# Attention value stage: weight spreads, tap products and pairwise sums moved to one tap order across the four engines

A Trainium2 kernel in raw Bass, reviewed for correctness before it was run.

## The reference

~~~python
import numpy as np
import jax
import jax.numpy as jnp
def _softmax(x, axis=-1):
    return jax.nn.softmax(x, axis=axis)
def _gelu(x):
    return jax.nn.gelu(x, approximate=True)
def _silu(x):
    return jax.nn.silu(x)
def _sigmoid(x):
    return jax.nn.sigmoid(x)
def _layernorm(x, axis=-1, eps=1e-05):
    m = jnp.mean(x, axis=axis, keepdims=True)
    v = jnp.var(x, axis=axis, keepdims=True)
    return (x - m) / jnp.sqrt(v + eps)
def _scatter_add(tgt, idx, src, axis=0):
    return tgt.at[idx].add(src)
def _segment_sum(src, seg, n):
    return jax.ops.segment_sum(src, seg, n)
kernel_name = 'mk_conv_preact_d2_conv_nchw256_r4_45886f'
def setup_inputs(seed: int=0):
    np.random.seed(seed)
    _w = jnp.asarray
    def _rec_inputs():
        import jax
        import jax.numpy as jnp
        _gk = jax.random.key(seed)
        x = 7.22e-05 + 1 * jax.random.normal(jax.random.fold_in(_gk, 1), (8, 64, 16, 16), jnp.float32)
        return x
    x = _rec_inputs()
    def _L0_conv_setup():
        import jax, jax.numpy as jnp
        from jax import lax
        import numpy as np
        NUM_HEADS = 8
        KW = 3
        def _avgpool3(x):
            s = lax.reduce_window(x, 0.0, lax.add, (1, 1, KW, KW), (1, 1, 1, 1), ((0, 0), (0, 0), (1, 1), (1, 1)))
            return s / (KW * KW)
        def _unfold3(y):
            B, h, w, C = y.shape
            yp = jnp.pad(y, ((0, 0), (1, 1), (1, 1), (0, 0)))
            return jnp.stack([yp[:, i:i + h, j:j + w, :] for i in range(KW) for j in range(KW)], axis=3)
        key = jax.random.key(seed)
        ks = jax.random.split(key, 9)
        B, C, H, W = (8, 64, 16, 16)
        sd = 0.02
        return {'x': jax.random.normal(ks[0], (B, C, H, W), jnp.float32), 'W_qkv': jax.random.normal(ks[1], (4 * C, C), jnp.float32) * sd, 'b_qkv': jnp.zeros((4 * C,), jnp.float32), 'W1': jax.random.normal(ks[2], (C // 2, C), jnp.float32) * sd, 'b1': jnp.zeros((C // 2,), jnp.float32), 'W2': jax.random.normal(ks[3], (C, C // 2), jnp.float32) * sd, 'b2': jnp.zeros((C,), jnp.float32), 'Wp': jax.random.normal(ks[4], (C, C), jnp.float32) * sd, 'bp': jnp.zeros((C,), jnp.float32)}
    _L0_conv_all = _L0_conv_setup()
    _L0_conv_in = {k: v for k, v in _L0_conv_all.items() if k in ('W_qkv', 'b_qkv', 'W1', 'b1', 'W2', 'b2', 'Wp', 'bp')}
    del _L0_conv_all
    def _L1_conv_setup():
        import jax, jax.numpy as jnp
        import numpy as np
        DG, K, PAD = (4, 3, 1)
        K2 = K * K
        def _mdcn(x, offset, mask, weight):
            B, C, H, W = x.shape
            Cg = C // DG
            off = offset.reshape(B, DG, K2, 2, H, W)
            dy, dx = (off[:, :, :, 0], off[:, :, :, 1])
            m = mask.reshape(B, DG, K2, H, W)
            ki = jnp.repeat(jnp.arange(K), K)
            kj = jnp.tile(jnp.arange(K), K)
            hh = jnp.arange(H, dtype=x.dtype)
            ww = jnp.arange(W, dtype=x.dtype)
            py = hh[None, None, None, :, None] - PAD + ki[None, None, :, None, None] + dy
            px = ww[None, None, None, None, :] - PAD + kj[None, None, :, None, None] + dx
            y0 = jnp.floor(py)
            x0 = jnp.floor(px)
            wy = py - y0
            wx = px - x0
            y0i = y0.astype(jnp.int32)
            x0i = x0.astype(jnp.int32)
            xf = x.reshape(B, DG, Cg, H * W)
            def gather(yi, xi):
                valid = ((yi >= 0) & (yi < H) & (xi >= 0) & (xi < W)).astype(x.dtype)
                idx = jnp.clip(yi, 0, H - 1) * W + jnp.clip(xi, 0, W - 1)
                g = jnp.take_along_axis(xf, idx.reshape(B, DG, 1, K2 * H * W), axis=3)
                return g.reshape(B, DG, Cg, K2, H, W) * valid[:, :, None]
            v = gather(y0i, x0i) * ((1 - wy) * (1 - wx))[:, :, None] + gather(y0i, x0i + 1) * ((1 - wy) * wx)[:, :, None] + gather(y0i + 1, x0i) * (wy * (1 - wx))[:, :, None] + gather(y0i + 1, x0i + 1) * (wy * wx)[:, :, None]
            v = v * m[:, :, None]
            wr = weight.reshape(-1, DG, Cg, K2)
            return jnp.einsum('ogck,bgckhw->bohw', wr, v)
        key = jax.random.key(seed)
        k1, k2, k3, k4 = jax.random.split(key, 4)
        B, C, H, W, O = (2, 64, 50, 50, 64)
        x = jax.random.normal(k1, (B, C, H, W), jnp.float32)
        w_om = jax.random.normal(k2, (DG * 3 * K2, C, K, K), jnp.float32) * 0.01
        b_om = jax.random.normal(k3, (DG * 3 * K2,), jnp.float32) * 0.1
        w_dcn = jax.random.normal(k4, (O, C, K, K), jnp.float32) * (1.0 / np.sqrt(C * K2))
        return {'x': x, 'w_om': w_om, 'b_om': b_om, 'w_dcn': w_dcn}
    _L1_conv_all = _L1_conv_setup()
    _L1_conv_in = {k: v for k, v in _L1_conv_all.items() if k in ('w_om', 'b_om', 'w_dcn')}
    del _L1_conv_all
    return {'x': x, 'L0_conv_W_qkv': _L0_conv_in['W_qkv'], 'L0_conv_b_qkv': _L0_conv_in['b_qkv'], 'L0_conv_W1': _L0_conv_in['W1'], 'L0_conv_b1': _L0_conv_in['b1'], 'L0_conv_W2': _L0_conv_in['W2'], 'L0_conv_b2': _L0_conv_in['b2'], 'L0_conv_Wp': _L0_conv_in['Wp'], 'L0_conv_bp': _L0_conv_in['bp'], 'L1_conv_w_om': _L1_conv_in['w_om'], 'L1_conv_b_om': _L1_conv_in['b_om'], 'L1_conv_w_dcn': _L1_conv_in['w_dcn']}
def reference(x, L0_conv_W_qkv, L0_conv_b_qkv, L0_conv_W1, L0_conv_b1, L0_conv_W2, L0_conv_b2, L0_conv_Wp, L0_conv_bp, L1_conv_w_om, L1_conv_b_om, L1_conv_w_dcn):
    import jax
    import jax.numpy as jnp
    def _L0_conv_ref(x, W_qkv, b_qkv, W1, b1, W2, b2, Wp, bp):
        import jax, jax.numpy as jnp
        from jax import lax
        import numpy as np
        NUM_HEADS = 8
        KW = 3
        def _avgpool3(x):
            s = lax.reduce_window(x, 0.0, lax.add, (1, 1, KW, KW), (1, 1, 1, 1), ((0, 0), (0, 0), (1, 1), (1, 1)))
            return s / (KW * KW)
        def _unfold3(y):
            B, h, w, C = y.shape
            yp = jnp.pad(y, ((0, 0), (1, 1), (1, 1), (0, 0)))
            return jnp.stack([yp[:, i:i + h, j:j + w, :] for i in range(KW) for j in range(KW)], axis=3)
        B, C, H, W = x.shape
        nH = NUM_HEADS
        hd = C // nH
        scale = hd ** (-0.5)
        y = _avgpool3(x).transpose(0, 2, 3, 1)
        qkv = y @ W_qkv.T + b_qkv
        qkv = qkv.reshape(B, H, W, C, 4)
        q, k, v, chans = (qkv[..., 0], qkv[..., 1], qkv[..., 2], qkv[..., 3])
        g = jax.nn.sigmoid(jax.nn.relu(chans @ W1.T + b1) @ W2.T + b2)
        qh = q.reshape(B, H, W, nH, hd)
        kp = _unfold3(k).reshape(B, H, W, KW * KW, nH, hd)
        vp = _unfold3(v).reshape(B, H, W, KW * KW, nH, hd)
        attn = jnp.einsum('bhwnd,bhwknd->bhwnk', qh, kp) * scale
        attn = jax.nn.softmax(attn, axis=-1)
        out = jnp.einsum('bhwnk,bhwknd->bhwnd', attn, vp).reshape(B, H, W, C)
        out = out * g + out
        out = out @ Wp.T + bp
        return out.transpose(0, 3, 1, 2)
    def _L1_conv_ref(x, w_om, b_om, w_dcn):
        import jax, jax.numpy as jnp
        import numpy as np
        DG, K, PAD = (4, 3, 1)
        K2 = K * K
        def _mdcn(x, offset, mask, weight):
            B, C, H, W = x.shape
            Cg = C // DG
            off = offset.reshape(B, DG, K2, 2, H, W)
            dy, dx = (off[:, :, :, 0], off[:, :, :, 1])
            m = mask.reshape(B, DG, K2, H, W)
            ki = jnp.repeat(jnp.arange(K), K)
            kj = jnp.tile(jnp.arange(K), K)
            hh = jnp.arange(H, dtype=x.dtype)
            ww = jnp.arange(W, dtype=x.dtype)
            py = hh[None, None, None, :, None] - PAD + ki[None, None, :, None, None] + dy
            px = ww[None, None, None, None, :] - PAD + kj[None, None, :, None, None] + dx
            y0 = jnp.floor(py)
            x0 = jnp.floor(px)
            wy = py - y0
            wx = px - x0
            y0i = y0.astype(jnp.int32)
            x0i = x0.astype(jnp.int32)
            xf = x.reshape(B, DG, Cg, H * W)
            def gather(yi, xi):
                valid = ((yi >= 0) & (yi < H) & (xi >= 0) & (xi < W)).astype(x.dtype)
                idx = jnp.clip(yi, 0, H - 1) * W + jnp.clip(xi, 0, W - 1)
                g = jnp.take_along_axis(xf, idx.reshape(B, DG, 1, K2 * H * W), axis=3)
                return g.reshape(B, DG, Cg, K2, H, W) * valid[:, :, None]
            v = gather(y0i, x0i) * ((1 - wy) * (1 - wx))[:, :, None] + gather(y0i, x0i + 1) * ((1 - wy) * wx)[:, :, None] + gather(y0i + 1, x0i) * (wy * (1 - wx))[:, :, None] + gather(y0i + 1, x0i + 1) * (wy * wx)[:, :, None]
            v = v * m[:, :, None]
            wr = weight.reshape(-1, DG, Cg, K2)
            return jnp.einsum('ogck,bgckhw->bohw', wr, v)
        om = jax.lax.conv_general_dilated(x, w_om, (1, 1), ((PAD, PAD), (PAD, PAD)), dimension_numbers=('NCHW', 'OIHW', 'NCHW')) + b_om[None, :, None, None]
        o1, o2, mask = jnp.split(om, 3, axis=1)
        offset = jnp.concatenate([o1, o2], axis=1)
        mask = jax.nn.sigmoid(mask)
        return jax.nn.relu(_mdcn(x, offset, mask, w_dcn))
    def _gn(v, G=32, eps=1e-05):
        B_, C_, H_, W_ = v.shape
        g = v.reshape(B_, G, C_ // G, H_, W_)
        m = jnp.mean(g, axis=(2, 3, 4), keepdims=True)
        s = jnp.var(g, axis=(2, 3, 4), keepdims=True)
        return ((g - m) / jnp.sqrt(s + eps)).reshape(v.shape)
    def _ln_c(v, eps=1e-06):
        m = jnp.mean(v, axis=1, keepdims=True)
        s = jnp.var(v, axis=1, keepdims=True)
        return (v - m) / jnp.sqrt(s + eps)
    def _ln_t(v, eps=1e-05):
        m = jnp.mean(v, axis=-1, keepdims=True)
        s = jnp.var(v, axis=-1, keepdims=True)
        return (v - m) / jnp.sqrt(s + eps)
    def _to_tokens(v):
        B_, C_, H_, W_ = v.shape
        return v.reshape(B_, C_, H_ * W_).transpose(0, 2, 1)
    def _from_tokens(t, like):
        B_, C_, H_, W_ = like.shape
        return t.transpose(0, 2, 1).reshape(B_, C_, H_, W_)
    x = x + _L0_conv_ref(_gn(x), L0_conv_W_qkv, L0_conv_b_qkv, L0_conv_W1, L0_conv_b1, L0_conv_W2, L0_conv_b2, L0_conv_Wp, L0_conv_bp)
    x = x + _L1_conv_ref(_gn(x), L1_conv_w_om, L1_conv_b_om, L1_conv_w_dcn)
    return x
_drawn_inputs = setup_inputs
def setup_inputs(seed=0):
    import zlib
    import numpy as np
    out = dict(_drawn_inputs(seed))
    spreads = {'L0_conv_b_qkv': (0.0, 0.301),
     'L0_conv_b1': (0.0, 2.0),
     'L0_conv_b2': (0.0, 2.0),
     'L0_conv_bp': (0.0, 0.1)}
    factors = {'L0_conv_W_qkv': 6.861, 'L0_conv_W1': 64.0, 'L0_conv_W2': 64.0}
    for name, (base, spread) in spreads.items():
        noise = np.random.default_rng([zlib.crc32(name.encode()), seed]).standard_normal(out[name].shape)
        drawn = base * np.exp(spread * noise) if base else spread * noise
        out[name] = jnp.asarray(drawn.astype(out[name].dtype))
    for name, factor in factors.items():
        out[name] = (out[name] * factor).astype(out[name].dtype)
    return out
~~~

## The kernel before

This version passed the check below.

Parts that the change does not touch are left out, as marked.

~~~python
import concourse.bass as bass
from concourse import mybir
from contextlib import ExitStack
B, C, H, W = 8, 64, 16, 16
HW = H * W
HALVES = 2
J = B // HALVES
P = HALVES * C
N = J * HW
ALL = B * HW
TAPS = 9
PH, PW = H + 2, W + 2
HEADS, HD = 8, 8
SCALE = float(HD) ** -0.5
EPS = 1e-5
GC = 2
DG = 4
CG = C // DG
PAIRS = (TAPS + 1) // 2
OM = 3 * DG * TAPS
ND = DG * TAPS
STACK = 3 * ND
STRIP = 2
STRIPS = H // STRIP
WROWS = P // W
REACH = 2
ROWS = STRIP + 2 * REACH
QUARTERS = ROWS // 2
SHIFTS = 7
CENTER = SHIFTS // 2
FIRST_ROW = -(1 + REACH) - ROWS * CENTER
SROWS = H + 2 * (1 + REACH)
TROWS = ROWS * (SHIFTS - 1) + SROWS
BANK = 512
HF = HW // 2
CHUNKS = 3
TC = TAPS // CHUNKS
CONV = [0, 1, 2, 3]
TAPSTEPS = 6
POOL_TAPS = 3
STEPS = TAPS
T = B * STEPS
WIDE = QUARTERS * HW
RING = 12
UNITS = T // 2
HX = 6
LEAD = 3
SIDE = STRIPS // 2
SP = STRIP * W
DX = DG * W
INNER = [(j, odd, m) for j in range(J) for odd in range(2) for m in range(1, 10 - odd)]
EDGE = [(j, odd, m) for j in range(J) for odd, m in ((0, 0), (0, 10), (1, 0), (1, 9))]
PAIRROWS = INNER + EDGE
SLOT = {w: n for n, w in enumerate(PAIRROWS)}
GROUPS = {True: len(INNER) // 4, False: len(PAIRROWS) // 4}
YW, YP = [HW, 2 * HW, 2 * HW], [0, 1, 3]
MSLOT = 3 * BANK + 3 * HW
MASKS = [{4: (0, 0), 5: (0, 1), 6: (0, 2), 8: (0, 3)}, {0: (0, 4), 2: (0, 5), 6: (1, 0), 8: (1, 1)},
         {0: (1, 2), 2: (1, 3), 6: (1, 4), 8: (1, 5)}, {0: (2, 0), 2: (2, 1), 6: (2, 2), 8: (2, 3)},
         {0: (2, 4), 2: (2, 5), 6: (3, 0), 8: (3, 1)}, {0: (3, 2), 2: (3, 3), 6: (3, 4), 8: (3, 5)}, {}, {}]
PIECES = [(0, 0, HW), (0, HW, BANK), (1, 0, BANK), (2, 0, BANK), (3, 0, BANK)]
PIECE_OF = {0: 0, 1: 1, 2: 2, 4: 3, 6: 4}
CONV_BANK = [4, 0, 6, 6, 4]
EARLY = 3
PAIRS_AT = {(0, m): (EARLY + m, 4) for m in range(6)} | {
    (1, 2): (9, 6), (1, 3): (10, 6), (1, 4): (11, 4), (1, 5): (12, 4),
    (2, 2): (13, 6), (2, 3): (14, 6), (2, 4): (15, 4), (2, 5): (16, 4)}
PARTS_AT = {(0, m + 1): (2, m) for m in range(5)} | {(1, m + 2): (3, m) for m in range(5)} | {(4, m): (4, m) for m in range(5)}
STAGE_AT = {(0, 0): 1, (0, 2): 2, (0, 7): 3}
LAST_CONV = 3
FAR = 5
CHUNK, VALS, SLICES = 3, 3, 6
SEL_Y = {1: 0, 3: 1, 7: 2}
BLOCKS = {6: (0, 0), 7: (0, 1), 8: (1, 0)}
LATE = {0: (1, 1), 1: (2, 0), 2: (2, 1)}
FINAL = 5
# ... lines 77 to 89 left out
def bass_local_attention_then_deformable_conv(nc, x, cf, wom, sel16, rows16, out):
    fp32, bf16, fp16 = mybir.dt.float32, mybir.dt.bfloat16, mybir.dt.float16
    i32, u16 = mybir.dt.int32, mybir.dt.uint16
    ALU = mybir.AluOpType
    ACT = mybir.ActivationFunctionType
    AX = mybir.AxisListType
    KEPT = [("gnp", P), ("gnd", P), ("ident", P), ("wfin", PAIRS * C), ("fold", C), ("bias", 8), ("table", 5)]
    ATTENTION = [("wqkv", 4 * P), ("w1", P), ("w2", P), ("wp", P), ("headsum", 2 * 32)]
    with ExitStack() as ctx:
        def sb(name, shape, dt=fp32):
            return ctx.enter_context(nc.sbuf_tensor(name, shape, dt))
        def sem(name):
            return ctx.enter_context(nc.semaphore(name))
# ... lines 103 to 132 left out
        PAD = J * PH * PW
# ... lines 134 to 148 left out
        ATT = [("pooled", N), ("q", N), ("chans", N), ("hidden", N), ("img", PAD), ("kpad", PAD), ("hsum", J * PH * W),
# ... lines 150 to 155 left out
        INSIDE = (SROWS - 2 * STRIP) * DX
# ... lines 157 to 170 left out
        ps = ctx.enter_context(nc.psum_tensor("ps", [P, 8 * BANK], fp32))
# ... lines 172 to 175 left out
        def padded(t):
            return t[:, :].rearrange("p (j r c) -> p j r c", j=J, r=PH)
        def shifted(t, tap):
            return padded(t)[:, :, tap // 3:tap // 3 + H, tap % 3:tap % 3 + W]
        def halfimages(ap, c):
            return grid(ap)[:, 2 * c:2 * c + 2]
        def grid(ap):
            return ap.rearrange("p (j r c) -> p j r c", j=J, r=H)
        def group_mask(rows):
# ... lines 185 to 206 left out
        def mask_of(i, part):
            c, side_ = divmod(i, 2)
            at = c % 2 * MSLOT
            if part < 2:
                m = masks[:, at:at + 3 * BANK].rearrange("p (k i n) -> p k i n", k=3, i=2)[:, :, side_, part * HF:(part + 1) * HF]
            else:
                m = masks[:, at + 3 * BANK:at + MSLOT].rearrange("p (k i n) -> p k i n", k=3, i=2)[:, :, side_]
            return m.rearrange("p k (s n) -> p s k n", n=SP)
        s_x = [sem("s_x0"), sem("s_x1")]
        s_cst, s_wom, s_sel, s_rows = sem("s_cst"), sem("s_wom"), sem("s_sel"), sem("s_rows")
        s_zero = sem("s_zero")
        s_bn = sem("s_bn")
        s_kept, s_bcast, s_byd, s_selxd, s_own = sem("s_kept"), sem("s_bcast"), sem("s_byd"), sem("s_selxd"), sem("s_own")
        s_perm, s_wtap, s_wzero, s_wfin = sem("s_perm"), sem("s_wtap"), sem("s_wzero"), sem("s_wfin")
        s_stats, s_pair, s_eps, s_rstd = sem("s_stats"), sem("s_pair"), sem("s_eps"), sem("s_rstd")
        s_pool, s_qkv, s_qps, s_ev, s_chans = (sem(n) for n in ("s_pool", "s_qkv", "s_qps", "s_ev", "s_chans"))
        s_up, s_hid, s_down, s_tanh, s_gate = (sem(n) for n in ("s_up", "s_hid", "s_down", "s_tanh", "s_gate"))
        s_prod, s_prodpool, s_log, s_dlog, s_exp, s_hi, s_lo = (sem(n) for n in (
            "s_prod", "s_prodpool", "s_log", "s_dlog", "s_exp", "s_hi", "s_lo"))
        s_hib = sem("s_hib")
        s_stacked, s_den, s_recip, s_rhi, s_rlo = (sem(n) for n in ("s_stacked", "s_den", "s_recip", "s_rhi", "s_rlo"))
        s_pb, s_pv, s_pbcopy, s_pvpool, s_pvsum, s_att, s_attn, s_proj = (sem(n) for n in (
            "s_pb", "s_pv", "s_pbcopy", "s_pvpool", "s_pvsum", "s_att", "s_attn", "s_proj"))
        s_dve = sem("s_dve")
        s_x2, s_x2seq = sem("s_x2"), sem("s_x2seq")
        s_tall, s_dup0, s_dup1 = sem("s_tall"), sem("s_dup0"), sem("s_dup1")
        s_conv, s_omraw, s_om, s_parts = (sem(n) for n in ("s_conv", "s_omraw", "s_om", "s_parts"))
        s_stack = {k: [sem(f"s_{k}stack{n}") for n in range(len(PIECES))] for k in "xym"}
        s_amaxed = sem("s_amaxed")
        s_amax, s_amaxT, s_choice = sem("s_amax"), sem("s_amaxT"), sem("s_choice")
        s_byrows = sem("s_byrows")
        s_staged, s_ybias, s_shiftbias = sem("s_staged"), sem("s_ybias"), sem("s_shiftbias")
        s_tr, s_xsa, s_xsd = sem("s_tr"), sem("s_xsa"), sem("s_xsd")
        s_mb, s_mask = sem("s_mb"), sem("s_mask")
        s_sely, s_absy, s_hiy, s_uy, s_loy = (sem(n) for n in ("s_sely", "s_absy", "s_hiy", "s_uy", "s_loy"))
# ... lines 242 to 247 left out
        PER = {s_selx: UNITS, s_absx: UNITS, s_hatx: UNITS, s_by: T, s_mult: T, s_chunk: CHUNK * B, s_vals: VALS * B, s_fin: B,
# ... lines 249 to 251 left out
        FEWER = {s_tr: 4, s_xsa: 2, s_xsd: 2}
        def reach(eng, signal, n, it):
            if not isinstance(it, int):
                eng.wait_ge(signal, it * PER[signal] - FEWER.get(signal, 0) + n)
            elif n > 0:
                eng.wait_ge(signal, n)
        def settled(eng, it):
            if not isinstance(it, int):
                eng.sem_inc(s_settled, 1)
        QKV = [(0, 0), (1, 0), (3, 0), (0, 1), (1, 1), (2, 0), (3, 1), (2, 1)]
        QKV_BANK = [6, 4, 3, 7, 5, 4, 6, 5]
        Q_OUT, K_OUT, V_OUT, CHANS_OUT = [1, 3], [2, 4], 7, [5, 8]
        RECIP = TAPS
        BORDER = [2, 0, 3, 1, 4, 5, 6, 7, RECIP, 8]
        PB = [4, 0, 6]
        PV = {t: n + 1 for n, t in enumerate(t for t in BORDER if t > 1)}
        block = ctx.enter_context(nc.Block())
        @block.sync
        def _(sp):
            for c in range(2):
                sp.dma_start(xin[:, c * BANK:(c + 1) * BANK], x[:, c * BANK:(c + 1) * BANK]).then_inc(s_x[c], 16)
            sp.dma_start(bcast[:, 2 * DG * P:], sel16["bcast"][:, 3 * DG * P:]).then_inc(s_bcast, 16)
            sp.dma_start(womt[:, :], wom).then_inc(s_wom, 16)
            sp.dma_start(selx[:, :].bitcast(u16), sel16["selx"]).then_inc(s_selxd, 16)
            sp.dma_start(bcast[:, 0:2 * DG * P], sel16["bcast"][:, DG * P:3 * DG * P]).then_inc(s_byd, 16)
            sp.dma_start(sely[:, :].bitcast(u16), sel16["sely"]).then_inc(s_sel, 16)
            for k in range(3):
                for a in range(2):
# ... lines 280 to 283 left out
            for k in "xym":
                sp.dma_start(stack[k][STACK:STACK + 2, :].bitcast(u16), rows16["x" if k == "x" else "y"]).then_inc(s_rows, 16)
            sp.wait_ge(s_x2, 2)
            for h in range(HALVES):
                sp.dma_start(x2seq[:, :].rearrange("c (j h n) -> c j h n", j=J, h=HALVES)[:, :, h, :],
                             images(x2)[h * C:(h + 1) * C]).then_inc(s_x2seq, 16)
            for p, piece in enumerate(PIECES):
                for i in range(3):
                    sp.wait_ge(s_parts, 3 * p + i + 1)
# ... lines 293 to 312 left out
        def _(pool):
            nc.gpsimd.memset(img[:, :], 0.0).then_inc(s_zero, 1)
            nc.gpsimd.memset(hsum[:, :], 0.0).then_inc(s_zero, 1)
            nc.gpsimd.memset(minushalf[:, :], -0.5).then_inc(s_zero, 1)
            nc.gpsimd.memset(kpad[:, :], 0.0).then_inc(s_zero, 1)
            nc.gpsimd.memset(vpad[:, :], 0.0).then_inc(s_zero, 1)
            nc.gpsimd.memset(wb[:, :], 0.0).then_inc(s_wzero, 1)
            nc.gpsimd.memset(dup[0], 0.0).then_inc(s_zero, 1)
            nc.gpsimd.memset(dup[1], 0.0).then_inc(s_zero, 1)
            pool.wait_ge(s_zero, 7)
            pool.wait_ge(s_eps, 1)
            nc.gpsimd.tensor_tensor(rstd[:, :], vareps[:, :], minushalf[:, :], ALU.pow).then_inc(s_rstd, 1)
            pool.wait_ge(s_kept, 16)
            nc.gpsimd.tensor_tensor(cross[:, :], ident[:, 0:C], ident[:, C:P], ALU.add).then_inc(s_stacked, 1)
            for c in range(2):
                pool.wait_ge(s_ev, K_OUT[c])
                for t in range(TAPS - POOL_TAPS, TAPS):
                    nc.gpsimd.tensor_tensor(halfimages(prod[:, t * N:(t + 1) * N], c), halfimages(q[:, :], c),
                                            shifted(kpad, t)[:, 2 * c:2 * c + 2], ALU.mult).then_inc(s_prodpool, 1)
            nc.gpsimd.memset(tall[:, :], 0.0).then_inc(s_zero, 1)
            pool.wait_ge(s_bcast, 16)
            nc.gpsimd.tensor_tensor(bcast[:, 2 * DG * P:(2 * DG + J) * P], bcast[:, 2 * DG * P:(2 * DG + J) * P],
                                    bcast[:, (2 * DG + J) * P:], ALU.add).then_inc(s_stacked, 1)
            pool.wait_ge(s_stacked, 2)
            for k in range(CHUNKS):
                pool.wait_ge(s_exp, k + 1)
                cols = slice(k * TC * HF, (k + 1) * TC * HF)
                nc.gpsimd.tensor_copy(halves[1][C:P, cols], dlog[C:P, cols]).then_inc(s_hib, 1)
            pool.wait_ge(s_hib, CHUNKS)
            pool.wait_ge(s_ev, V_OUT)
            for t in range(2):
                pool.wait_ge(s_pbcopy, t + 1)
                nc.gpsimd.tensor_tensor(grid(prod[:, t * N:(t + 1) * N]), grid(prod[:, t * N:(t + 1) * N]),
                                        shifted(vpad, t), ALU.mult).then_inc(s_pvpool, 1)
            pool.wait_ge(s_pvpool, 2)
            nc.gpsimd.tensor_tensor(prod[:, 0:N], prod[:, 0:N], prod[:, N:2 * N], ALU.add).then_inc(s_pvpool, 1)
            pool.wait_ge(s_pv, PV[7])
            nc.gpsimd.tensor_tensor(prod[:, 6 * N:7 * N], prod[:, 6 * N:7 * N], prod[:, 7 * N:8 * N],
                                    ALU.add).then_inc(s_pvpool, 1)
            pool.wait_ge(s_byd, 16)
            for a in range(2):
                src = bcast[:, 0:2 * DG * P].rearrange("p (d a r x) -> p a r d x", d=DG, a=2, r=WROWS)[:, a, 0:ROWS]
                dst = by_rows[:, a * QUARTERS * P:(a + 1) * QUARTERS * P].rearrange("p (r d x) -> p r d x", r=ROWS, d=DG)
                nc.gpsimd.tensor_copy(dst, src).then_inc(s_byrows, 1)
            pool.wait_ge(s_eps, 2)
            nc.gpsimd.tensor_tensor(rstd[:, :], vareps[:, :], minushalf[:, :], ALU.pow).then_inc(s_rstd, 1)
            for i in range(3):
                pool.wait_ge(s_parts, i + 1)
                pool.dma_start(*sent("x", PIECES[0], i)).then_inc(s_stack["x"][0], 16)
            def stage(j, shift):
                rows = images(tall)[:, j, bass.ds(shift * (ROWS * W), SROWS * W)].rearrange("p (r x) -> p r x", r=SROWS)
                nc.gpsimd.tensor_tensor(staged_image(j), rows.unsqueeze(2).to_broadcast([P, SROWS, DG, W]), group_mask(SROWS),
                                        ALU.mult).then_inc(s_staged, 1)
            def low_y(i, e, it):
                k, w = 3 * i + e, YW[e]
                d = disty[C:P, k % 2 * BANK:k % 2 * BANK + w]
                hi = haty[i % 2][C:P, YP[e] * HW:YP[e] * HW + w]
                reach(pool, s_hiy, k + 1, it)
                settled(pool, it)
                nc.gpsimd.tensor_scalar(d, d, 1.0, 0.0, ALU.min, ALU.max).then_inc(s_uy, 1)
                reach(pool, s_uy, 2 * k - 1, it)
                settled(pool, it)
                nc.gpsimd.tensor_scalar(d, d, -1.0, 1.0, ALU.add, ALU.mult).then_inc(s_uy, 1)
                reach(pool, s_uy, 2 * k, it)
                if k == 1:
                    reach(pool, s_loy, 1, it)
                nc.gpsimd.tensor_tensor(hi, d, hi, ALU.add).then_inc(s_loy, 1)
            def sampling(it):
                for e in range(1, 3):
# ... lines 382 to 386 left out
            sampling(0)
            pool.wait_ge(s_choice, 1)
            passes = pool.value_load(choice[0:1, 0:1], min_val=1, max_val=SHIFTS)
            with pool.If(passes > 1):
                with pool.Fori(1, passes) as it:
                    pool.wait_ge(s_acc, it * B)
                    shift = nc.s_assert_within((it - 1) + it // (CENTER + 1), 0, SHIFTS - 1)
                    for j in range(J):
# ... lines 395 to 397 left out
        def _(act):
# ... lines 399 to 410 left out
            wb3 = wb[:, :].rearrange("p (k h o) -> p k h o", k=3, h=2)
            nc.scalar.copy(wa3[lower, 0:3:2], straight[lower, 0:2]).then_inc(s_wfin, 1)
            nc.scalar.copy(wa3[lower, 1], swapped[lower, 0]).then_inc(s_wfin, 1)
            nc.scalar.copy(wa3[upper, 0:3:2], straight[upper, 1:3]).then_inc(s_wfin, 1)
            nc.scalar.copy(wa3[upper, 1], swapped[upper, 2]).then_inc(s_wfin, 1)
            nc.scalar.copy(wb3[lower, 0:3:2, 0], straight[lower, 3:5]).then_inc(s_wfin, 1)
            nc.scalar.copy(wb3[lower, 1, 0], swapped[lower, 3]).then_inc(s_wfin, 1)
            nc.scalar.copy(wb3[upper, 0:3:2, 1], swapped[upper, 3:5]).then_inc(s_wfin, 1)
            nc.scalar.copy(wb3[upper, 1, 1], straight[upper, 3]).then_inc(s_wfin, 1)
            def out_of_q(c):
                act.wait_ge(s_qkv, 3 * c + 1)
                nc.scalar.activation(bank(6 + c), bank(6 + c), ACT.Identity, bias=bias[:, 0:1],
                                     scale=1.0 / TAPS).then_inc(s_qps, 1)
                act.wait_ge(s_qps, c + 1)
                nc.scalar.copy(q[:, c * BANK:(c + 1) * BANK], bank(6 + c)).then_inc(s_ev, 1)
                out_of_qkv(3 * c + 1)
            def out_of_qkv(n):
                t, c = QKV[n]
                dst = {1: shifted(kpad, 4)[:, 2 * c:2 * c + 2], 2: shifted(vpad, 4)[:, 2 * c:2 * c + 2],
                       3: halfimages(chans[:, :], c)}[t]
                act.wait_ge(s_qkv, n + 1)
                nc.scalar.activation(dst, bank(QKV_BANK[n]).rearrange("p (j r c) -> p j r c", j=2, r=H), ACT.Identity,
                                     bias=bias[:, t:t + 1], scale=1.0 / TAPS).then_inc(s_ev, 1)
            for c in range(2):
                out_of_q(c)
            for n in (2, 5):
                out_of_qkv(n)
            for k in range(CHUNKS):
                act.wait_ge(s_dlog, k + 1)
                cols = slice(k * TC * HF, (k + 1) * TC * HF)
                nc.scalar.activation(dlog[:, cols], dlog[:, cols], ACT.Exp, scale=SCALE).then_inc(s_exp, 1)
                act.wait_ge(s_exp, k + 1)
                nc.scalar.copy(halves[0][0:C, cols], dlog[0:C, cols]).then_inc(s_hi, 1)
                if k == 0:
                    out_of_qkv(7)
            out_of_qkv(6)
            for c in range(2):
                act.wait_ge(s_up, c + 1)
                nc.scalar.activation(hidden[:, c * BANK:(c + 1) * BANK], bank(3 - c), ACT.Relu,
                                     bias=bias[:, 4:5]).then_inc(s_hid, 1)
            def spread_out(n):
                pos = BORDER.index(n)
                act.wait_ge(s_pb, pos + 1)
                nc.scalar.copy(prod[:, n * N:(n + 1) * N], bank(PB[pos % 3], 2)).then_inc(s_pbcopy, 1)
            spread_out(0)
            act.wait_ge(s_chans, 2)
            for c in range(2):
                act.wait_ge(s_down, c + 1)
                nc.scalar.activation(gate[:, c * BANK:(c + 1) * BANK], bank(3 - c), ACT.Tanh, bias=b2half[:, :],
                                     scale=0.5).then_inc(s_tanh, 1)
            spread_out(1)
            for c in range(2):
                act.wait_ge(s_tanh, c + 1)
                nc.scalar.activation(gate[:, c * BANK:(c + 1) * BANK], gate[:, c * BANK:(c + 1) * BANK], ACT.Identity,
                                     bias=threehalf[:, :], scale=0.5).then_inc(s_gate, 1)
            act.wait_ge(s_recip, 1)
            for c in range(2):
                high, _ = parts_at(c)
                nc.scalar.copy(halves[c][high, TAPS * HF:], den[high]).then_inc(s_rhi, 1)
            def second_half():
                act.wait_ge(s_tall, J)
                act.wait_ge(s_zero, 7)
                source = images(tall)[C:P, :, -FIRST_ROW * W:(-FIRST_ROW + H) * W].rearrange("p j (r c) -> p j r c", r=H)
                nc.scalar.copy(shifted(dup[1], 4)[0:C], source).then_inc(s_dup1, 1)
                nc.scalar.copy(shifted(dup[1], 3)[C:P], source).then_inc(s_dup1, 1)
            def offsets(p):
                n, lo, hi = PIECES[p]
# ... lines 478 to 482 left out
            def window_out(g, it, src):
                reach(act, s_tr, g + 1, it)
                nc.scalar.copy(xs[:, g * BANK:(g + 1) * BANK], bank(src)).then_inc(s_xsa, 1)
            def mask_out(c, k, it):
                reach(act, s_mb, SLICES * c + k + 1, it)
                if c >= 2:
                    reach(act, s_vals, VALS * 2 * (c - 1) - (1 if k < 3 else 0), it)
                nc.scalar.copy(mask_slice(c, k), bank(7)[:, 0:BANK if k < 3 else HW]).then_inc(s_mask, 1)
            def distance_y(i, e, it):
                k, w = 3 * i + e, YW[e]
# ... lines 493 to 554 left out
        def _(dve):
# ... lines 556 to 567 left out
            def norm(src, n):
# ... lines 569 to 572 left out
                link(nc.vector.tensor_tensor(gap2[:, :], gap, gap, ALU.mult))
                nc.vector.scalar_tensor_tensor(vareps[:, :], gap2[:, :], EPS, var, ALU.add, ALU.add).then_inc(s_eps, 1)
                dve.wait_ge(s_rstd, n)
            def normalise(dst, src, j, rows=slice(0, P)):
# ... lines 577 to 587 left out
            for c in range(2):
# ... lines 589 to 594 left out
                link(nc.vector.tensor_tensor(po, hs[:, :, 0:H, :], hs[:, :, 1:H + 1, :], ALU.add))
                nc.vector.tensor_tensor(po, po, hs[:, :, 2:H + 2, :], ALU.add).then_inc(s_pool, 1)
            dve.wait_ge(s_kept, 16)
            nc.vector.tensor_reduce(own[:, :], ident.rearrange("p (h d c) -> p d h c", h=HALVES, d=DG), AX.XY,
                                    ALU.add).then_inc(s_own, 1)
            for n in range(1, SHIFTS):
                shift = n - 1 + n // (CENTER + 1)
                nc.vector.memset(shiftbias[:, n:n + 1], -float(ROWS * (shift - CENTER))).then_inc(s_shiftbias, 1)
            nc.vector.memset(threehalf[:, :], 1.5).then_inc(s_chans, 1)
            nc.vector.tensor_scalar(b2half[:, :], bias[:, 5:6], 0.5, None, ALU.mult).then_inc(s_chans, 1)
            for c in range(2):
                dve.wait_ge(s_ev, K_OUT[c])
                for t in range(TAPS - POOL_TAPS):
                    nc.vector.tensor_tensor(halfimages(prod[:, t * N:(t + 1) * N], c),
                                            bank(6 + c).rearrange("p (j r c) -> p j r c", j=2, r=H),
                                            shifted(kpad, t)[:, 2 * c:2 * c + 2], ALU.mult).then_inc(s_prod, 1)
            dve.wait_ge(s_log, 2 * TAPS)
            logits = ps[:, 0:TAPS * HF].rearrange("p (t n) -> p t n", t=TAPS)
            d3 = dlog[:, :].rearrange("p (t n) -> p t n", t=TAPS)
            link(nc.vector.tensor_reduce(lmax[:, :], logits.rearrange("p t n -> p n t"), AX.X, ALU.max))
            for k in range(CHUNKS):
                taps = slice(k * TC, (k + 1) * TC)
                nc.vector.tensor_tensor(d3[:, taps], logits[:, taps], lmax[:, :].unsqueeze(1).to_broadcast([P, TC, HF]),
                                        ALU.subtract).then_inc(s_dlog, 1)
            def low_parts(k):
                dve.wait_ge(s_exp, k + 1)
                cols = slice(k * TC * HF, (k + 1) * TC * HF)
                for c in range(2):
                    high, low_ = parts_at(c)
                    dve.wait_ge(s_hib if c else s_hi, k + 1)
                    nc.vector.tensor_tensor(halves[c][low_, cols], dlog[high, cols], halves[c][high, cols],
                                            ALU.subtract).then_inc(s_lo, 1)
            def pv_product(t):
                pos = BORDER.index(t)
                dve.wait_ge(s_pb, pos + 1)
                nc.vector.tensor_tensor(grid(prod[:, t * N:(t + 1) * N]), grid(bank(PB[pos % 3], 2)),
                                        shifted(vpad, t), ALU.mult).then_inc(s_pv, 1)
            def pv_sum(a, b):
                dve.wait_ge(s_pv, PV[b])
                nc.vector.tensor_tensor(prod[:, a * N:(a + 1) * N], prod[:, a * N:(a + 1) * N],
                                        prod[:, b * N:(b + 1) * N], ALU.add).then_inc(s_pvsum, 1)
            low_parts(0)
            low_parts(1)
            dve.wait_ge(s_ev, V_OUT)
            pv_product(2)
            low_parts(2)
            pv_product(3)
            pv_sum(2, 3)
            pv_product(4)
            pv_product(5)
            dve.wait_ge(s_den, 1)
            nc.vector.reciprocal(den[:, :], bank(2)[:, 0:HF]).then_inc(s_recip, 1)
            pv_sum(4, 5)
            dve.wait_ge(s_recip, 1)
            for c in range(2):
                high, low_ = parts_at(c)
                dve.wait_ge(s_rhi, c + 1)
                nc.vector.tensor_tensor(halves[c][low_, TAPS * HF:], den[high], halves[c][high, TAPS * HF:],
                                        ALU.subtract).then_inc(s_rlo, 1)
            pv_product(6)
            pv_product(7)
            pos = BORDER.index(RECIP)
            dve.wait_ge(s_pb, pos + 1)
            dve.wait_ge(s_gate, 2)
            nc.vector.tensor_tensor(gate[:, :], bank(PB[pos % 3], 2), gate[:, :], ALU.mult).then_inc(s_pv, 1)
            pv_product(8)
            dve.wait_ge(s_pv, PV[RECIP])
            for c in range(2):
                dve.wait_ge(s_att, c + 1)
                cols = slice(c * BANK, (c + 1) * BANK)
                nc.vector.tensor_tensor(att[:, cols], bank(2 + c), gate[:, cols], ALU.mult).then_inc(s_attn, 1)
            for c in range(2):
                cols = slice(c * BANK, (c + 1) * BANK)
                dve.wait_ge(s_proj, c + 1)
                nc.vector.scalar_tensor_tensor(x2[:, cols], bank(c), bias[:, 6:7], xin[:, cols], ALU.add,
                                               ALU.add).then_inc(s_x2, 1)
            for c in range(2):
                dve.wait_ge(s_x2, c + 1)
# ... lines 673 to 675 left out
            for j in range(J):
                normalise(shifted(dup[0], 4)[low, j], x2, j, low)
                normalise(shifted(dup[0], 3)[C:P, j], x2, j, low).then_inc(s_dup0, 1)
            dve.wait_ge(s_zero, 8)
            for j in range(J):
                normalise(tall[:, :].rearrange("p (j r c) -> p j r c", j=J, r=TROWS)[
                    :, j, -FIRST_ROW:-FIRST_ROW + H, :], x2, j).then_inc(s_tall, 1)
            def stage(j):
# ... lines 684 to 686 left out
                nc.vector.tensor_tensor(homes[j].rearrange("p (r d x) -> p r d x", d=DG, x=W), rows,
                                        group_mask(SROWS - 2 * STRIP), ALU.mult).then_inc(s_staged, 1)
            def offset_part(p, step):
                n, lo, hi = PIECES[p]
# ... lines 691 to 711 left out
            def low_y(it):
                d, hi = disty[C:P, 0:YW[0]], haty[0][C:P, 0:YW[0]]
                reach(dve, s_hiy, 1, it)
                nc.vector.tensor_scalar(d, d, 1.0, -1.0, ALU.min, ALU.add).then_inc(s_uy0, 1)
                reach(dve, s_uy0, 1, it)
                nc.vector.tensor_tensor(hi, d, hi, ALU.add).then_inc(s_loy, 1)
            def window_out(g, it, src):
                reach(dve, s_tr, g + 1, it)
                nc.vector.tensor_copy(xs[:, g * BANK:(g + 1) * BANK], bank(src)).then_inc(s_xsd, 1)
            def multiply(t, it):
# ... lines 722 to 732 left out
                nc.vector.tensor_tensor(pairs, rows, cols.unsqueeze(1).to_broadcast([P, QUARTERS, HW]),
                                        ALU.mult).then_inc(s_mult, 1)
            def values(i, part, it):
                reach(dve, s_chunk, CHUNK * i + part + 1, it)
# ... lines 737 to 743 left out
                dst = vals[:, part * w:(part + 1) * w].rearrange("p (s k n) -> p s k n", k=3, n=SP)
                nc.vector.tensor_tensor(dst, sums, mask_of(i, part), ALU.mult).then_inc(s_vals, 1)
            def accumulate(i, it):
                reach(dve, s_fin, i + 1, it)
# ... lines 748 to 752 left out
                else:
                    nc.vector.tensor_tensor(a, lower, a, ALU.add).then_inc(s_half, 1)
                    reach(dve, s_half, i + 1, it)
                nc.vector.tensor_tensor(a, upper, a, ALU.add).then_inc(s_acc, 1)
            def finish(i, n):
                if n == 1:
                    dve.wait_ge(s_acc, i + 1)
                nc.vector.scalar_tensor_tensor(result[:, i * HW:(i + 1) * HW], acc[:, i * HW:(i + 1) * HW], 0.0,
                                               in_order(x2seq, i), ALU.max, ALU.add).then_inc(s_y, 1)
            def farthest():
                dve.wait_ge(s_amaxT, 1)
                link(nc.vector.tensor_reduce(far[0:1, 0:1], bank(6)[0:1, 0:OM], AX.X, ALU.max))
                link(nc.vector.tensor_scalar(far[0:1, 1:2], far[0:1, 0:1], float(REACH), float(SHIFTS - 1), ALU.is_gt,
                                             ALU.mult))
                nc.vector.tensor_scalar(choice[0:1, 0:1], far[0:1, 1:2], 1.0, None, ALU.add).then_inc(s_choice, 1)
            def sampling(it):
                for t in range(T):
# ... lines 770 to 830 left out
        def _(pe):
# ... lines 832 to 856 left out
            def logits(t, c, n):
# ... lines 858 to 861 left out
                for part in range(2):
                    for j in (2 * c, 2 * c + 1):
                        ins = nc.tensor.matmul(ps[32 * j:32 * j + 32, t * HF:(t + 1) * HF],
                                               cst["headsum"][:, 32 * part:32 * part + 32],
                                               prod[:, t * N + j * HW + part * HF:][:, 0:HF], start=(part == 0),
                                               stop=(part == 1), skip_group_check=True)
                ins.then_inc(s_log, 1)
            mine = TAPS - POOL_TAPS
            for c in range(2):
                for k in range(POOL_TAPS):
                    logits(2 * k, c, c * mine + 2 * k + 1)
                    logits(2 * k + 1, c, c * mine + 2 * k + 2)
                    logits(mine + k, c, c * POOL_TAPS + k + 1)
            pe.wait_ge(s_ev, K_OUT[1])
            qkv(5)
            pe.wait_ge(s_prod, 2 * mine)
            pe.wait_ge(s_ev, Q_OUT[1])
            qkv(6)
            qkv(7)
            def up(c):
                pe.wait_ge(s_ev, CHANS_OUT[c])
                nc.tensor.matmul(bank(3 - c), cst["w1"], chans[:, c * BANK:(c + 1) * BANK], start=True,
                                 stop=True).then_inc(s_up, 1)
            up(0)
            pe.wait_ge(s_ev, V_OUT)
            pe.wait_ge(s_stacked, 2)
            def pv_total(t, signal, count):
                pe.wait_ge(signal, count)
                for c in range(2):
                    ins = nc.tensor.matmul(bank(2 + c), ident, prod[:, t * N + c * BANK:][:, 0:BANK],
                                           start=(t == 2), stop=(t == 6))
                    if t == 6:
                        ins.then_inc(s_att, 1)
            def spread(t):
                pos = BORDER.index(t)
                if t == RECIP:
                    pe.wait_ge(s_rlo, 2)
                else:
                    pe.wait_ge(s_lo, 2 * (t // TC + 1))
                if pos >= 3:
                    before = BORDER[pos - 3]
                    if before < 2:
                        pe.wait_ge(s_pbcopy, before + 1)
                    else:
                        pe.wait_ge(s_pv, PV[before])
                for i in range(2 * J):
                    at = (2 * DG + i % J) * P
                    ins = nc.tensor.matmul(ps[:, PB[pos % 3] * BANK + i * HF:][:, 0:HF], bcast[:, at:at + P],
                                           halves[i // J][:, t * HF:(t + 1) * HF], start=True, stop=True)
                ins.then_inc(s_pb, 1)
            spread(2)
            spread(0)
            up(1)
            spread(3)
            for c in range(2):
                pe.wait_ge(s_hid, c + 1)
                nc.tensor.matmul(bank(3 - c), cst["w2"], hidden[:, c * BANK:(c + 1) * BANK], start=True,
                                 stop=True).then_inc(s_down, 1)
            spread(1)
            spread(4)
            spread(5)
            pe.wait_ge(s_tanh, 2)
            for c in range(2):
                rows = slice(c * C, (c + 1) * C)
                for t in range(TAPS):
                    ins = nc.tensor.matmul(bank(2)[rows, 0:HF], cross[:, :], halves[c][:, t * HF:(t + 1) * HF], start=(t == 0),
                                           stop=(t == TAPS - 1))
            ins.then_inc(s_den, 1)
            spread(6)
            spread(7)
            pe.wait_ge(s_recip, 1)
            pv_total(2, s_pvsum, 1)
            spread(RECIP)
            pv_total(4, s_pvsum, 2)
            spread(8)
            for sums in ((0, s_pvpool, 3), (8, s_pv, PV[8]), (6, s_pvpool, 4)):
                pv_total(*sums)
            for c in range(2):
                pe.wait_ge(s_attn, c + 1)
                dense(0, cst["wp"], att, c, s_proj)
            keep_warm(2)
            pair_stats(2)
            keep_warm(4)
            def convolve(p, k):
                n, lo, hi = PIECES[p]
                h, j = n // 2, n % 2 * 2 + lo // HW
                ky, single = divmod(k, 2)
                if k == 0:
                    if h == 0:
                        pe.wait_ge(s_dup0, n % 2 * 2 + hi // HW)
                    else:
                        pe.wait_ge(s_dup1, 2)
                ins = nc.tensor.matmul(bank(CONV_BANK[p])[0:OM, lo:hi], womt[:, k * OM:(k + 1) * OM],
                                       shifted(dup[h], 3 * ky + 2 * single)[:, j:j + (hi - lo) // HW], start=(k == 0),
                                       stop=(k == TAPSTEPS - 1), skip_group_check=True)
                if k == TAPSTEPS - 1:
# ... lines 958 to 1089 left out
            def sampling(it):
                for t in range(T):
# ... lines 1092 to 1126 left out
                    if (i, m) in PAIRS_AT and isinstance(it, int):
# ... lines 1128 to 1130 left out
                        else:
                            pe.wait_ge(s_vals, VALS * (i - 1) + (2 if m == 2 else 3))
                        if g in (4, 8, 12):
                            pe.wait_ge(s_staged, {4: 2, 8: 3, 12: 4}[g])
# ... lines 1135 to 1194 left out
def _layout(a):
# ... lines 1196 to 1227 left out
    table = np.tile([-float(WROWS) * (s - CENTER) for s in (2, 0, 1, 3, 4)], (P, 1))
# ... lines 1229 to 1272 left out
def kernel(**inputs):
# ... lines 1274 to 1278 left out
    d = {k: nc.dram_tensor("in_" + k, v.shape, mybir.dt.from_np(v.dtype), kind="ExternalInput").ap() for k, v in arrays.items()}
    out = nc.dram_tensor("out", (C, ALL), mybir.dt.float32, kind="ExternalOutput").ap()
# ... lines 1281 to 1287 left out
~~~

## The change

The change gives the value stage one uniform flow. PE spreads each tap's softmax weights into a three-deep ring of PSUM bank pairs, DVE multiplies every tap with the shifted `vpad`, and GpSimd adds neighbouring products pairwise before PE totals them. This removes the ScalarE copies out of PSUM (`spread_out`), the GpSimd products for taps 0 and 1 and the DVE sums. The denominator matmuls move earlier, so that the reciprocal and its own spread overlap with the remaining taps.

~~~diff
--- before.py
+++ after.py
@@ -224,10 +224,10 @@
         s_prod, s_prodpool, s_log, s_dlog, s_exp, s_hi, s_lo = (sem(n) for n in (
             "s_prod", "s_prodpool", "s_log", "s_dlog", "s_exp", "s_hi", "s_lo"))
         s_hib = sem("s_hib")
         s_stacked, s_den, s_recip, s_rhi, s_rlo = (sem(n) for n in ("s_stacked", "s_den", "s_recip", "s_rhi", "s_rlo"))
-        s_pb, s_pv, s_pbcopy, s_pvpool, s_pvsum, s_att, s_attn, s_proj = (sem(n) for n in (
-            "s_pb", "s_pv", "s_pbcopy", "s_pvpool", "s_pvsum", "s_att", "s_attn", "s_proj"))
+        s_pb, s_pv, s_pvsum, s_att, s_attn, s_proj = (sem(n) for n in (
+            "s_pb", "s_pv", "s_pvsum", "s_att", "s_attn", "s_proj"))
         s_dve = sem("s_dve")
         s_x2, s_x2seq = sem("s_x2"), sem("s_x2seq")
         s_tall, s_dup0, s_dup1 = sem("s_tall"), sem("s_dup0"), sem("s_dup1")
         s_conv, s_omraw, s_om, s_parts = (sem(n) for n in ("s_conv", "s_omraw", "s_om", "s_parts"))
@@ -261,11 +261,11 @@
         QKV = [(0, 0), (1, 0), (3, 0), (0, 1), (1, 1), (2, 0), (3, 1), (2, 1)]
         QKV_BANK = [6, 4, 3, 7, 5, 4, 6, 5]
         Q_OUT, K_OUT, V_OUT, CHANS_OUT = [1, 3], [2, 4], 7, [5, 8]
         RECIP = TAPS
-        BORDER = [2, 0, 3, 1, 4, 5, 6, 7, RECIP, 8]
+        BORDER = [0, 1, 2, 3, 4, 5, 6, RECIP, 7, 8]
         PB = [4, 0, 6]
-        PV = {t: n + 1 for n, t in enumerate(t for t in BORDER if t > 1)}
+        PV = {t: n + 1 for n, t in enumerate(BORDER)}
         block = ctx.enter_context(nc.Block())
         @block.sync
         def _(sp):
             for c in range(2):
@@ -338,18 +338,12 @@
                 pool.wait_ge(s_exp, k + 1)
                 cols = slice(k * TC * HF, (k + 1) * TC * HF)
                 nc.gpsimd.tensor_copy(halves[1][C:P, cols], dlog[C:P, cols]).then_inc(s_hib, 1)
             pool.wait_ge(s_hib, CHUNKS)
-            pool.wait_ge(s_ev, V_OUT)
-            for t in range(2):
-                pool.wait_ge(s_pbcopy, t + 1)
-                nc.gpsimd.tensor_tensor(grid(prod[:, t * N:(t + 1) * N]), grid(prod[:, t * N:(t + 1) * N]),
-                                        shifted(vpad, t), ALU.mult).then_inc(s_pvpool, 1)
-            pool.wait_ge(s_pvpool, 2)
-            nc.gpsimd.tensor_tensor(prod[:, 0:N], prod[:, 0:N], prod[:, N:2 * N], ALU.add).then_inc(s_pvpool, 1)
-            pool.wait_ge(s_pv, PV[7])
-            nc.gpsimd.tensor_tensor(prod[:, 6 * N:7 * N], prod[:, 6 * N:7 * N], prod[:, 7 * N:8 * N],
-                                    ALU.add).then_inc(s_pvpool, 1)
+            for t in range(0, TAPS - 1, 2):
+                pool.wait_ge(s_pv, PV[t + 1])
+                nc.gpsimd.tensor_tensor(prod[:, t * N:(t + 1) * N], prod[:, t * N:(t + 1) * N],
+                                        prod[:, (t + 1) * N:(t + 2) * N], ALU.add).then_inc(s_pvsum, 1)
             pool.wait_ge(s_byd, 16)
             for a in range(2):
                 src = bcast[:, 0:2 * DG * P].rearrange("p (d a r x) -> p a r d x", d=DG, a=2, r=WROWS)[:, a, 0:ROWS]
                 dst = by_rows[:, a * QUARTERS * P:(a + 1) * QUARTERS * P].rearrange("p (r d x) -> p r d x", r=ROWS, d=DG)
@@ -447,19 +441,13 @@
             for c in range(2):
                 act.wait_ge(s_up, c + 1)
                 nc.scalar.activation(hidden[:, c * BANK:(c + 1) * BANK], bank(3 - c), ACT.Relu,
                                      bias=bias[:, 4:5]).then_inc(s_hid, 1)
-            def spread_out(n):
-                pos = BORDER.index(n)
-                act.wait_ge(s_pb, pos + 1)
-                nc.scalar.copy(prod[:, n * N:(n + 1) * N], bank(PB[pos % 3], 2)).then_inc(s_pbcopy, 1)
-            spread_out(0)
             act.wait_ge(s_chans, 2)
             for c in range(2):
                 act.wait_ge(s_down, c + 1)
                 nc.scalar.activation(gate[:, c * BANK:(c + 1) * BANK], bank(3 - c), ACT.Tanh, bias=b2half[:, :],
                                      scale=0.5).then_inc(s_tanh, 1)
-            spread_out(1)
             for c in range(2):
                 act.wait_ge(s_tanh, c + 1)
                 nc.scalar.activation(gate[:, c * BANK:(c + 1) * BANK], gate[:, c * BANK:(c + 1) * BANK], ACT.Identity,
                                      bias=threehalf[:, :], scale=0.5).then_inc(s_gate, 1)
@@ -628,36 +616,32 @@
                 pos = BORDER.index(t)
                 dve.wait_ge(s_pb, pos + 1)
                 nc.vector.tensor_tensor(grid(prod[:, t * N:(t + 1) * N]), grid(bank(PB[pos % 3], 2)),
                                         shifted(vpad, t), ALU.mult).then_inc(s_pv, 1)
-            def pv_sum(a, b):
-                dve.wait_ge(s_pv, PV[b])
-                nc.vector.tensor_tensor(prod[:, a * N:(a + 1) * N], prod[:, a * N:(a + 1) * N],
-                                        prod[:, b * N:(b + 1) * N], ALU.add).then_inc(s_pvsum, 1)
             low_parts(0)
             low_parts(1)
             dve.wait_ge(s_ev, V_OUT)
+            pv_product(0)
+            pv_product(1)
+            low_parts(2)
             pv_product(2)
-            low_parts(2)
             pv_product(3)
-            pv_sum(2, 3)
-            pv_product(4)
-            pv_product(5)
             dve.wait_ge(s_den, 1)
             nc.vector.reciprocal(den[:, :], bank(2)[:, 0:HF]).then_inc(s_recip, 1)
-            pv_sum(4, 5)
+            pv_product(4)
             dve.wait_ge(s_recip, 1)
             for c in range(2):
                 high, low_ = parts_at(c)
                 dve.wait_ge(s_rhi, c + 1)
                 nc.vector.tensor_tensor(halves[c][low_, TAPS * HF:], den[high], halves[c][high, TAPS * HF:],
                                         ALU.subtract).then_inc(s_rlo, 1)
+            pv_product(5)
             pv_product(6)
-            pv_product(7)
             pos = BORDER.index(RECIP)
             dve.wait_ge(s_pb, pos + 1)
             dve.wait_ge(s_gate, 2)
             nc.vector.tensor_tensor(gate[:, :], bank(PB[pos % 3], 2), gate[:, :], ALU.mult).then_inc(s_pv, 1)
+            pv_product(7)
             pv_product(8)
             dve.wait_ge(s_pv, PV[RECIP])
             for c in range(2):
                 dve.wait_ge(s_att, c + 1)
@@ -888,9 +872,9 @@
             def pv_total(t, signal, count):
                 pe.wait_ge(signal, count)
                 for c in range(2):
                     ins = nc.tensor.matmul(bank(2 + c), ident, prod[:, t * N + c * BANK:][:, 0:BANK],
-                                           start=(t == 2), stop=(t == 6))
+                                           start=(t == 0), stop=(t == 6))
                     if t == 6:
                         ins.then_inc(s_att, 1)
             def spread(t):
                 pos = BORDER.index(t)
@@ -899,44 +883,42 @@
                 else:
                     pe.wait_ge(s_lo, 2 * (t // TC + 1))
                 if pos >= 3:
                     before = BORDER[pos - 3]
-                    if before < 2:
-                        pe.wait_ge(s_pbcopy, before + 1)
-                    else:
-                        pe.wait_ge(s_pv, PV[before])
+                    pe.wait_ge(s_pv, PV[before])
                 for i in range(2 * J):
                     at = (2 * DG + i % J) * P
                     ins = nc.tensor.matmul(ps[:, PB[pos % 3] * BANK + i * HF:][:, 0:HF], bcast[:, at:at + P],
                                            halves[i // J][:, t * HF:(t + 1) * HF], start=True, stop=True)
                 ins.then_inc(s_pb, 1)
+            spread(0)
+            spread(1)
+            up(1)
             spread(2)
-            spread(0)
-            up(1)
-            spread(3)
             for c in range(2):
                 pe.wait_ge(s_hid, c + 1)
                 nc.tensor.matmul(bank(3 - c), cst["w2"], hidden[:, c * BANK:(c + 1) * BANK], start=True,
                                  stop=True).then_inc(s_down, 1)
-            spread(1)
-            spread(4)
-            spread(5)
+            spread(3)
             pe.wait_ge(s_tanh, 2)
             for c in range(2):
                 rows = slice(c * C, (c + 1) * C)
                 for t in range(TAPS):
                     ins = nc.tensor.matmul(bank(2)[rows, 0:HF], cross[:, :], halves[c][:, t * HF:(t + 1) * HF], start=(t == 0),
                                            stop=(t == TAPS - 1))
             ins.then_inc(s_den, 1)
+            spread(4)
+            spread(5)
+            pe.wait_ge(s_recip, 1)
+            pv_total(0, s_pvsum, 1)
             spread(6)
+            spread(RECIP)
+            pv_total(2, s_pvsum, 2)
             spread(7)
-            pe.wait_ge(s_recip, 1)
-            pv_total(2, s_pvsum, 1)
-            spread(RECIP)
-            pv_total(4, s_pvsum, 2)
             spread(8)
-            for sums in ((0, s_pvpool, 3), (8, s_pv, PV[8]), (6, s_pvpool, 4)):
-                pv_total(*sums)
+            pv_total(4, s_pvsum, 3)
+            pv_total(8, s_pv, PV[8])
+            pv_total(6, s_pvsum, 4)
             for c in range(2):
                 pe.wait_ge(s_attn, c + 1)
                 dense(0, cst["wp"], att, c, s_proj)
             keep_warm(2)
~~~

## The check

The check is the build for the chip, then a run in the instruction-level simulator with its race detector on. The run must end, and the outputs must be finite and agree with the reference within bounds. The ways it can end:

A. it passes
B. a data race: two accesses to the same memory (SBUF, PSUM or DRAM) that nothing orders, a PSUM bank conflict among them
C. a semaphore race: a wait that different increments can meet, or an increment or clear that is not ordered with a wait and can change what the wait sees
D. deadlock or hang: instructions wait on each other for ever, whether the build finds the cycle, the simulator stops, or the run times out
E. NaN or inf turns up in an output or on the way
F. wrong values: finite, but they differ from the reference by more than the check allows
G. a read of memory that was never written or still holds another tile's data, or an access out of bounds
H. the build refuses the kernel: no space, an operand or instruction that the hardware rules do not allow, or a check of the builder such as low-precision accumulation
I. the chip stops the program with an error

## The review, before the run

**`halves` into the denominator matmuls (least trusted).** The denominator loop reads `halves[c][:, t * HF:(t + 1) * HF]` for all nine taps on all partitions. Three engines write chunk 2 (taps 6 to 8):
- ScalarE writes the high part of `halves[0]` (`s_hi`).
- GpSimd writes the high part of `halves[1]` (`s_hib`).
- DVE writes both low parts in `low_parts(2)`, which takes `s_lo` from 4 to 6.

PE therefore needs `s_lo >= 6`, or something that implies it.

Before the change, `spread(4)` and `spread(5)` ran ahead of the denominator. `spread(5)` is at position 5 of the old `BORDER`, so it waited for `PV[3]` = 2. DVE issued `pv_product(3)` after `low_parts(2)`, so that wait covered chunk 2, and through DVE's own wait it covered `s_hib` 3 as well. The wait on `s_lo` in `spread(5)` was only 4.

After the change, only spreads 0 to 3 come first:
- `spread(0)`, `spread(1)` and `spread(2)` wait for `s_lo >= 2`.
- `spread(3)` waits for `s_lo >= 4` and `s_pv >= PV[0]` = 1.
- DVE's order is now `pv_product(0)`, `pv_product(1)`, `low_parts(2)`, so `s_pv >= 1` says nothing about chunk 2.
- `pe.wait_ge(s_tanh, 2)` orders ScalarE's exps and high copies by program order. The tanh depends on `s_down` and on two early DVE setup instructions (`s_chans`), so it does not cover `low_parts(2)` or the third GpSimd copy.

The matmuls for taps 6, 7 and 8 are thus unordered against DVE's writes of `halves[c][low_, cols]`. For `c = 1` they are also unordered against GpSimd's write of `halves[1][C:P, cols]`. The first PE wait for `s_lo >= 6` is in `spread(6)`, after the denominator. By rough timing, two DVE products of 1024 columns precede `low_parts(2)`, while PE waits for two tanh passes, so the two sides finish close together. A lucky order would still leave no happens-before edge. If PE came first, it would read unwritten or old bytes.

**Product counts: safe.** `PV` gives taps 0 to 6 the values 1 to 7, RECIP 8, tap 7 9 and tap 8 10. DVE increments `s_pv` in exactly that order.

**Pair sums: safe.** GpSimd waits for 2, 4, 6 and 9, and is now the only incrementer of `s_pvsum`. PE waits for 1, 2, 3 and 4 in matching order.

**Ring of banks: safe.** Positions use bank pairs 4, 0, 6 in rotation. From position 3 on, `pe.wait_ge(s_pv, PV[before])` names the tap that last used the pair.
- Position 0 overwrites the V projection after `s_ev >= 7`.
- Position 1 overwrites the logits after `s_lo >= 2`, which follows DVE's subtracts.
- Position 2 overwrites bank 6 after `up(1)` has waited for `s_ev >= 8`.

**Banks 2 and 3: safe.** The denominator writes bank 2 after `s_tanh` 2. `pv_total(0, ...)` follows `s_recip` 1. The accumulation order is 0, 2, 4, 8, 6, with `start=(t == 0)` and `stop=(t == 6)`.

**Reciprocal path: safe.** `spread(RECIP)` waits for `s_rlo` 2, which follows both `s_rhi` copies. The gate product waits for `s_pb` 8 and `s_gate` 2.

**Deadlock: none found.** `pv_product(3)` needs only `spread(3)`, which needs `s_pv` 1 and `s_lo` 4. The denominator needs no later product. `spread(4)` to `spread(8)` each wait for a product three positions back.

**Operands and numerics: safe.** GpSimd touches only SBUF `prod`, and each DVE product has one PSUM input. The sums are the same nine terms in another association.

A 4%, B 86%, C 1%, D 1%, E 4%, F 2%, G 1%, H 1%, I 0%.

Forecast: B

## The result

The version failed with a data race.

~~~text
RaceCondition: Single-core race (core 0)
READ(haty) without proper synchronization with prior op WRITE(haty) which is DVE instruction #55, but this READ is only synchronized with DVE instructions through #53.
Prior Instruction I-1978 : DVE TensorTensor wait:S[s_hi]>=3 out=[dt.float16@haty_set+164608:[[2560, 64], [1, 384]]] in=[dt.float32@windows_attention_set+11952:[[15360, 64], [1, 384]], dt.float16@haty_set+768:[[2560, 64], [1, 384]]] op=AluOpType.subtract  update:S[s_lo]++1
Current Instruction I-3478 :  PE Matmult out=[dt.float32@ps_set+1024:[[4096, 64], [1, 128]]] in=[dt.float16@haty_set+768:[[2560, 128], [1, 128]], dt.float16@cross_set:[[64, 128], [1, 64]]] start_tensor_calc=False stop_tensor_calc=False tile_size=(128, 64) tile_position=(0, 0) 
~~~

## The repair

A later version passed the same check. Against the failing version:

~~~diff
--- before.py
+++ after.py
@@ -894,18 +894,19 @@
             spread(1)
             up(1)
             spread(2)
             for c in range(2):
                 pe.wait_ge(s_hid, c + 1)
                 nc.tensor.matmul(bank(3 - c), cst["w2"], hidden[:, c * BANK:(c + 1) * BANK], start=True,
                                  stop=True).then_inc(s_down, 1)
             spread(3)
             pe.wait_ge(s_tanh, 2)
+            pe.wait_ge(s_lo, 2 * CHUNKS)
             for c in range(2):
                 rows = slice(c * C, (c + 1) * C)
                 for t in range(TAPS):
                     ins = nc.tensor.matmul(bank(2)[rows, 0:HF], cross[:, :], halves[c][:, t * HF:(t + 1) * HF], start=(t == 0),
                                            stop=(t == TAPS - 1))
             ins.then_inc(s_den, 1)
             spread(4)
             spread(5)
             pe.wait_ge(s_recip, 1)
~~~

## Why

**The fault.** PE's denominator loop reads `halves[c][:, t * HF:(t + 1) * HF]` for all nine taps. In the failing version no PE wait before it covers DVE's writes of taps 6 to 8 in that buffer.

**Decoding the message.** The tool prints the buffer as `haty`, with rows of 2560 elements.
- The write starts at 164608 = 64 × 2560 + 768, so at partition 64, column 768. It covers 64 partitions and 384 columns.
- With `HF` = 128, columns 768 to 1151 are taps 6, 7 and 8.
- It reads partitions 0 to 63 of the same columns, subtracts, waits for `s_hi` 3 and updates `s_lo`. That is `low_parts(2)` with `c = 0`.
- The matmul reads column 768, width 128, on all 128 partitions. It writes `ps` from 1024 = 2 × `BANK`, neither starting nor stopping a group. That is the denominator matmul for `c = 0`, `t = 6`.

**Why nothing orders them.** PE's order in the failing version is `spread(0)`, `spread(1)`, `up(1)`, `spread(2)`, the `w2` matmuls, `spread(3)`, the wait on `s_tanh`, then the denominator.
- Spreads 0 to 2 wait for `s_lo` 2 and `spread(3)` waits for `s_lo` 4. The last chunk raises `s_lo` from 4 to 6.
- `spread(3)` is at position 3, so `before` is tap 0 and it waits for `s_pv` 1.
- DVE issues `pv_product(0)`, `pv_product(1)`, then `low_parts(2)`. The wait for `s_pv` 1 stops at the first of these.

Counted back from the write at #55, the second product is #54 and the first is #53. This matches "only synchronized with DVE instructions through #53", if that numbering leaves out separate waits. The wait on `s_tanh` is raised by ScalarE and orders ScalarE's own copies, not this DVE write.

**Why the earlier version passed.** There, `spread(4)` and `spread(5)` ran before the denominator. `spread(5)` was at position 5 and waited for the product of tap 3, which was `s_pv` 2. DVE issued `pv_product(3)` after `low_parts(2)`. The protection was a side effect of the bank-ring wait. The change removed it by moving the denominator ahead of those spreads. With the new `PV`, a wait for `s_pv` 1 or even 2 is met by a product that precedes `low_parts(2)`.

**The repair.** The single added line, `pe.wait_ge(s_lo, 2 * CHUNKS)`, waits for 6.
- Only `low_parts` raises `s_lo` in the code shown: two increments for each of three chunks. The value 6 therefore means that every low part of the nine taps is written.
- The last of these instructions first waits for `s_hib` 3, so the wait also covers GpSimd's copies into `halves[1][C:P, cols]`. The one before it waits for `s_hi` 3.
- This cures the fault: the wait is on the writing instructions' own semaphore and stands directly before the reads. No data path or operand changes.
- It adds no cycle. `low_parts(2)` follows `pv_product(1)`, which of PE's spreads needs the first two, already issued; its other waits (`s_ev`, `s_exp`, `s_hi`, `s_hib`) do not depend on the denominator or on anything PE issues after it.

The repair leaves the pair sums on GpSimd, the new `BORDER` and `PV`, the order of the `pv_total` calls and the removal of `spread_out` as they were, and that version passed. None of them needed correction.

**Not settled.** The message names one pair. Taps 7 and 8, and the `c = 1` reads against DVE and GpSimd, lack the same edge by the code, but no report shows them. Keeping the denominator behind `spread(5)` should also order the reads, since that spread waits for `s_pv` 3, which is `pv_product(2)` after `low_parts(2)` (not run).

## On a chip

It could do harm on a chip: if PE reached taps 6 to 8 before DVE, the denominator would sum unwritten or old low parts and the softmax denominator could come out wrong, with nothing in the code to report it. This rests on the code and on the Trainium skill's "Trainium Architecture — The Big Picture", which says that the engines run in parallel, synchronise only through semaphores, and that unsynchronised access to the same memory is a real hazard. Nothing shown tells which side would arrive first on a chip.

## The review in hindsight

The review forecast B and named the pair that the tool reported: the denominator matmuls for the last chunk against DVE's write of `halves[c][low_, cols]`.

The deciding step was to ask what each earlier PE wait implies in DVE's program order, instead of trusting that many waits precede the read. It found that the old `spread(5)` wait for `PV[3]` had covered chunk 2. It then found that "`s_pv >= 1` says nothing about chunk 2" in the new order. The message's "through #53" agrees with that.

It also closed the tempting way out, the wait on `s_tanh`, by following what that semaphore depends on.

One remark had little support: "the two sides finish close together" is a timing guess that counts instructions but gives no times. The review did not rest on it, and said that a lucky order would still leave no happens-before edge.

The claims about GpSimd's third copy follow from the code, but the single message does not confirm them.

## What to carry to other kernels

When a consumer is moved earlier in an engine's stream, list every buffer range it reads and find, for each writer, the exact wait value that covers the last write. A wait placed for another purpose, such as freeing a ring slot, may have been the only cover, and that cover can be lost when the order changes. Prefer a wait on a writer's own semaphore at the count of its last write, directly before the reads, and check for every other writer whether that wait implies its writes too, as `s_lo` 6 does here through DVE's wait for `s_hib` 3, or whether it needs a wait of its own.
